# A change to a kernel

A Trainium2 kernel in raw Bass. Each change is traced through the code before it is run; then its result is given, and at the end why.

## The inputs

From the reference program:

~~~python
kernel_name = 'mk_perceiver_d1_seqx_r4_047d55'
~~~

The reference program's inputs, by name, type and shape:

~~~text
x: float32 [2, 64, 512]
ctx_2048: float32 [2, 1024, 512]
mask_BxSxS2_ff0: float32 [2, 64, 1024]
L0_xattn_wq: float32 [512, 512]
L0_xattn_bq: float32 [512]
L0_xattn_wk: float32 [512, 512]
L0_xattn_bk: float32 [512]
L0_xattn_wv: float32 [512, 512]
L0_xattn_bv: float32 [512]
L0_xattn_wo: float32 [512, 512]
L0_xattn_bo: float32 [512]
L0_attn_Wkd: float32 [128, 512]
L0_attn_bkd: float32 [128]
L0_attn_Wqd: float32 [384, 512]
L0_attn_bqd: float32 [384]
L0_attn_Wku: float32 [2048, 128]
L0_attn_bku: float32 [2048]
L0_attn_Wvu: float32 [2048, 128]
L0_attn_bvu: float32 [2048]
L0_attn_Wqu: float32 [2048, 384]
L0_attn_bqu: float32 [2048]
L0_attn_Wkr: float32 [1024, 512]
L0_attn_bkr: float32 [1024]
L0_attn_Wqr: float32 [1024, 384]
L0_attn_bqr: float32 [1024]
L0_attn_Wo: float32 [512, 2048]
L0_attn_bo: float32 [512]
L0_ffn_gate_w: float32 [16, 512]
L0_ffn_gate_b: float32 [16]
L0_ffn_w1_shared: float32 [512, 352]
L0_ffn_w2_shared: float32 [352, 512]
L0_ffn_w3_shared: float32 [512, 352]
L0_ffn_w1_routed: float32 [16, 512, 352]
L0_ffn_w2_routed: float32 [16, 352, 512]
L0_ffn_w3_routed: float32 [16, 512, 352]
~~~

## The kernel

This version passes the check below. Parts that the changes do not touch are left out, as marked.

~~~python
from contextlib import ExitStack
import concourse.bass as bass
from concourse import mybir
F32 = mybir.dt.float32
F32R = mybir.dt.float32r
BF16 = mybir.dt.bfloat16
ALU = mybir.AluOpType
ACT = mybir.ActivationFunctionType
AX = mybir.AxisListType
P = 128
B, S, D = 2, 64, 512
KEYS = 1024
KT = D // P
XH, XD = 16, 32
NPAIR = XH // 2
H, DH, DR = 16, 128, 64
DQ = 384
QT = DQ // P
HG = 4
NE, TOPK, FH = 16, 4, 352
FT = 3
FP = FT * P
CH = 512
ITEM = 2048
RAW = 3
ERAW = 4
QMAX, QEPS = 127.0, 1e-8
ROUND = 1.5 * 2.0 ** 23
NEG = -1e30
X_SCALE = XD ** -0.5
M_SCALE = (DH + DR) ** -0.5
W13 = 2 * KT * FH
W2 = FT * D
def build(nc, a, out):
    ctx = ExitStack()
    with ctx:
        def sb(name, shape, dt=F32):
            return ctx.enter_context(nc.sbuf_tensor(name, shape, dt))
        def sem(name):
            return ctx.enter_context(nc.semaphore(name))
        raw = sb("raw", [P, RAW, ITEM])
        area = sb("area", [P, 17408])
        hl = sb("hl", [P, 2 * (W13 + W2) * 2], F32R)
        kbuf = area[:, 0:4096].rearrange("p (g k) -> p g k", g=4)
        vbuf = [area[:, 4096 * (1 + b):4096 * (2 + b)].rearrange("p (t n) -> p t n", t=8) for b in range(B)]
# ... lines 46 to 51 left out
        EW = W13 + W2
        raws = raw[:, :, :].rearrange("p r n -> p (r n)")
        slots = [area[:, EW * i:EW * (i + 1)] for i in range(3)] + [raws[:, 0:EW]]
        eraw13 = [t[:, 0:W13] for t in slots]
        eraw2 = [t[:, W13:EW] for t in slots]
        qT = area[:, 9216:11264].rearrange("p (h t) -> p h t", h=H)
        kT = area[:, 11264:13312].rearrange("p (h t) -> p h t", h=H)
# ... lines 59 to 61 left out
        def pair(base):
            return [hl[:, base:base + ITEM], hl[:, base + ITEM:base + 2 * ITEM]]
# ... lines 64 to 66 left out
        def halves_of(g, lo_, hi_):
            return [hl[:, (2 * (1 - g) + i) * EW + lo_:(2 * (1 - g) + i) * EW + hi_] for i in range(2)]
        e13 = [halves_of(g, 0, W13) for g in range(2)]
        e2 = [halves_of(g, W13, EW) for g in range(2)]
        x = sb("x", [P, D])
        y = sb("y", [P, D])
# ... lines 73 to 113 left out
        stage = [y[:, :], ob[:, :]]
        h1c = [tmp[:, 0:FH], ob[:, 0:FH]]
        vv = [mask[:, 0:FH], mask[:, 512:512 + FH]]
        h3 = [qd[:, 0:FP], qd[:, 512:512 + FP]]
        hT = [t[:, 0:FT, :] for t in cT]
        proj = [ctx.enter_context(nc.psum_tensor(f"proj{i}", [P, 512], F32)) for i in range(2)]
        sps = ctx.enter_context(nc.psum_tensor("sps", [P, 1024], F32))
        tps = [ctx.enter_context(nc.psum_tensor(f"tps{i}", [P, 512], F32)) for i in range(2)]
        pvp = ctx.enter_context(nc.psum_tensor("pvp", [P, 512], F32))
        misc = ctx.enter_context(nc.psum_tensor("misc", [P, 512], F32))
# ... lines 124 to 126 left out
        wop = tps[0]
        h2p = [sps[:, 0:FH], sps[:, 512:512 + FH]]
        raw_in = [sem(f"raw_in{i}") for i in range(RAW)]
        hi_done, lo_done, hi_dve, lo_pool = sem("hi_done"), sem("lo_done"), sem("hi_by_dve"), sem("lo_by_pool")
# ... lines 131 to 159 left out
        pad_ready, tri_ready, qr_zero = sem("pad_ready"), sem("tri_ready"), sem("qr_zero")
        e13_in = [sem(f"e13_in{g}") for g in range(ERAW)]
        e2_in = [sem(f"e2_in{g}") for g in range(ERAW)]
        f_hi13, f_lo13, f_hi2, f_lo2 = sem("f_hi13"), sem("f_lo13"), sem("f_hi2"), sem("f_lo2")
        f_h1, f_h2, f_h1c, f_v, f_silu, f_h3 = sem("f_h1_mm"), sem("f_h2_mm"), sem("f_h1_copied"), sem("f_product"), sem("f_silu"), sem("f_h3")
        f_t, f_thi, f_tlo, f_out = sem("f_t_mm"), sem("f_t_hi"), sem("f_t_lo"), sem("f_out_mm")
        res_ready, out_done = sem("result_ready"), sem("out_done")
        stream = [(a["wk"], ITEM), (a["ctx"][0], ITEM), (a["wv"], ITEM)] + [(a["ctx"][c], ITEM) for c in (1, 2, 3)]
        N_X = len(stream)
# ... lines 169 to 174 left out
        CTX_Q = [1, 3, 4, 5]
        WD_Q, WKR_Q, WQR_Q, WKU_Q, WVU_Q, WQU_Q, WOM_Q = 6, 7, 9, 11, 12, 13, 17
        HI_DVE, LO_POOL = WOM_Q + 2, (WOM_Q + 1, WOM_Q + 2, WOM_Q + 3)
        def hi_count(q):
            return q + 1 - (q > HI_DVE)
        def split_at(q):
            if q in LO_POOL:
                return lo_pool, LO_POOL.index(q) + 1
            return lo_done, q + 1 - sum(p < q for p in LO_POOL)
# ... lines 184 to 200 left out
        def rows(v):
            return v.partition_broadcast(P)
        def e_of(w, e):
            return w[e] if isinstance(e, int) else w[bass.ds(e, 1)].rearrange("e d n -> (e d) n")
        @block.sync
        def _(sp):
            def item(q):
                if q >= RAW:
                    sp.wait_ge(lo_done, q - RAW + 1)
                sp.dma_start(raw[:, q % RAW, 0:stream[q][1]], stream[q][0]).then_inc(raw_in[q % RAW], 16)
            def expert(s, w1, w3, w2):
                sp.dma_start(eraw13[s][:, 0:KT * FH], w1.rearrange("(p k) n -> p (k n)", k=KT)).then_inc(e13_in[s], 16)
                sp.dma_start(eraw13[s][:, KT * FH:W13], w3.rearrange("(p k) n -> p (k n)", k=KT)).then_inc(e13_in[s], 16)
                sp.dma_start(eraw2[s][:, 0:2 * D].rearrange("p (t n) -> p t n", t=2),
                             w2[0:2 * P, :].rearrange("(t p) n -> p t n", p=P)).then_inc(e2_in[s], 16)
                sp.dma_start(eraw2[s][0:FH - 2 * P, 2 * D:3 * D], w2[2 * P:FH, :]).then_inc(e2_in[s], 16)
            def routed(s, n):
                sp.wait_ge(f_lo13, n - ERAW + 1)
                sp.wait_ge(f_lo2, n - ERAW + 1)
                expert(s, *(e_of(a[w], n - 1) for w in ("w1r", "w3r", "w2r")))
            for k in range(KT):
                for q in range(2):
                    c = slice(k * D, (k + 1) * D)
                    done = raw_in[q] if k == KT - 1 else first_in[KT * q + k]
                    sp.dma_start(raw[:, q, c], stream[q][0][:, c]).then_inc(done, 16)
            sp.dma_start(bkT[:, :], a["bkT"]).then_inc(bk_in, 16)
            sp.dma_start(x[:, :], a["x"]).then_inc(x_in, 16)
            item(2)
            sp.dma_start(wq_raw, a["wq"]).then_inc(wq_in, 16)
            sp.dma_start(bias_b[:, :], rows(a["bv"])).then_inc(bv_in, 16)
            item(3)
            sp.dma_start(bias_a[:, :], rows(a["bq"])).then_inc(bq_in, 16)
            sp.dma_start(wo_raw, a["wo"]).then_inc(wo_in, 16)
            item(4)
            sp.dma_start(mask[0:S, :], a["mask"][0:S, :]).then_inc(mask_in, 16)
            sp.dma_start(mask[S:P, :], a["mask"][0:S, :]).then_inc(mask_in, 16)
            item(5)
            sp.dma_start(hbias[:, :, :], a["hbias"]).then_inc(small_in, 16)
            sp.dma_start(gw[:, :, :], a["gw"]).then_inc(small_in, 16)
            sp.dma_start(gb[:, :], rows(a["gb"])).then_inc(small_in, 16)
            sp.dma_start(rope[:, :, :], a["rope"]).then_inc(small_in, 16)
            for q in range(6, 13):
                item(q)
            sp.wait_ge(pad_ready, 2)
            expert(0, a["w1s"], a["w3s"], a["w2s"])
            for q in range(WQU_Q, WOM_Q + 4):
                item(q)
            expert(1, a["w1r"][0], a["w3r"][0], a["w2r"][0])
            sp.wait_ge(pad_ready, 3)
            expert(2, a["w1r"][1], a["w3r"][1], a["w2r"][1])
            sp.wait_ge(pad_ready, 4)
            expert(3, a["w1r"][2], a["w3r"][2], a["w2r"][2])
            with sp.Fori(0, (NE - ERAW) // 4) as i:
                for j in range(4):
                    routed(j, 4 * i + 4 + j)
            routed(0, NE)
            sp.wait_ge(res_ready, 1)
            sp.dma_start(out, x[:, :]).then_inc(out_done, 16)
            sp.wait_ge(out_done, 16)
        def rotate(nceng, eng, t, b, step, base, done):
            tv = t.rearrange("p (h r) -> p h r", h=H)
            bv = b.rearrange("p (h r) -> p h r", h=H)
            half = DR // 2
            nceng.tensor_tensor(bv[:, :, 0:half], tv[:, :, half:DR],
                                rope[:, 1:2, 0:half].to_broadcast([P, H, half]), ALU.mult).then_inc(step, 1)
            nceng.tensor_tensor(bv[:, :, half:DR], tv[:, :, 0:half],
                                rope[:, 1:2, half:DR].to_broadcast([P, H, half]), ALU.mult).then_inc(step, 1)
            eng.wait_ge(step, base + 2)
            nceng.tensor_tensor(tv, tv, rope[:, 0:1, :].to_broadcast([P, H, DR]), ALU.mult).then_inc(step, 1)
            eng.wait_ge(step, base + 3)
            nceng.tensor_tensor(t, t, b, ALU.add).then_inc(done, 1)
        @block.gpsimd
        def _(gp):
            def inverse_deviation(n):
                gp.wait_ge(stats, n + 1)
                nc.gpsimd.tensor_scalar(small[:, 60:61], mv[:, 1:2], 1e-5, None, ALU.add).then_inc(vareps, 1)
                gp.wait_ge(vareps, n + 1)
                nc.gpsimd.tensor_tensor(small[:, 61:62], small[:, 60:61], power[:, :], ALU.pow).then_inc(rstd, 1)
            nc.gpsimd.memset(power[:, :], -0.5).then_inc(consts, 1)
            nc.gpsimd.memset(identb[:, :], 0.0).then_inc(consts, 1)
            nc.gpsimd.memset(ident[:, :], 0.0).then_inc(consts, 1)
            nc.gpsimd.memset(ones[:, :], 1.0).then_inc(consts, 1)
            gp.wait_ge(consts, 4)
            for m in (identb, ident):
                gp.affine_select(out=m[:, :], in_=m[:, :], compare_op=ALU.not_equal, fill=1.0, base=0,
                                 pattern=[[-1, P]], channel_multiplier=1).then_inc(consts, 1)
            inverse_deviation(0)
            nc.gpsimd.memset(qd[:, :], 0.0).then_inc(consts, 1)
            nc.gpsimd.memset(cmask[:, :], 0.0).then_inc(consts, 1)
            gp.wait_ge(consts, 8)
            gp.affine_select(out=cmask[:, :], in_=cmask[:, :], compare_op=ALU.is_ge, fill=NEG, base=0,
                             pattern=[[-1, P]], channel_multiplier=1).then_inc(consts, 1)
            gp.wait_ge(consts, 9)
            nc.gpsimd.memset(cmask[S:P, 0:S], NEG).then_inc(consts, 1)
            gp.wait_ge(consts, 10)
            gp.wait_ge(q_ready, 1)
            gp.dma_start(bias_a[:, :], rows(a["bo"])).then_inc(bo_in, 16)
            gp.wait_ge(s_red, NPAIR)
            gp.dma_start(mask[0:S, :], a["mask"][S:P, :]).then_inc(mask1_in, 16)
            gp.dma_start(mask[S:P, :], a["mask"][S:P, :]).then_inc(mask1_in, 16)
            gp.wait_ge(v_out, 16)
            gp.dma_start(bias_b[:, :], rows(a["bd"])).then_inc(bd_in, 16)
            gp.wait_ge(x_bias, 1)
            gp.dma_start(bias_a[:, :], rows(a["bom"])).then_inc(bom_in, 16)
            gp.wait_ge(pv_mm, 2 * NPAIR)
            for i in range(2):
                nc.gpsimd.memset(eraw2[i][96:P, 2 * D:3 * D], 0.0).then_inc(pad_ready, 1)
            gp.wait_ge(pad_ready, 2)
            gp.wait_ge(q_mm, 2)
            gp.dma_start(brope[:, 0:1024], rows(a["bkr"])).then_inc(brope_in, 16)
            gp.dma_start(brope[:, 1024:2048], rows(a["bqr"])).then_inc(brope_in, 16)
            inverse_deviation(1)
            gp.wait_ge(krn_r, 2)
            gp.wait_ge(small_in, 64)
            gp.wait_ge(s_mm, 2 * NPAIR)
            rotate(nc.gpsimd, gp, krn, qd[:, 0:1024], ropek_step, 0, kr_roped)
            gp.wait_ge(qrn_r, 2)
            rotate(nc.gpsimd, gp, qrn, qd[:, 1024:2048], ropeq_step, 0, qr_roped)
            gp.wait_ge(qr_roped, 1)
            nc.gpsimd.memset(qd[DR:P, 1024:2048], 0.0).then_inc(qr_zero, 1)
            gp.wait_ge(qr_zero, 1)
            gp.wait_ge(qrT_mm, 2)
            nc.gpsimd.memset(qrn[0:DR, :], 0.0).then_inc(qr_zero2, 1)
            gp.wait_ge(qr_zero2, 1)
            def lo(q, made, count):
                gp.wait_ge(made, count)
                nc.gpsimd.tensor_tensor(where[q][1][:, :], raw[:, q % RAW, :], where[q][0][:, :], ALU.subtract).then_inc(lo_pool, 1)
            lo(LO_POOL[0], hi_done, hi_count(LO_POOL[0]))
            gp.wait_ge(lo_pool, 1)
            gp.wait_ge(ms_mm, 4)
            nc.gpsimd.memset(eraw2[2][96:P, 2 * D:3 * D], 0.0).then_inc(pad_ready, 1)
            gp.wait_ge(pad_ready, 3)
            lo(LO_POOL[1], hi_dve, 1)
            gp.wait_ge(lo_pool, 2)
            lo(LO_POOL[2], hi_done, hi_count(LO_POOL[2]))
            gp.wait_ge(ma_mm, 4)
            gp.wait_ge(lo_pool, 3)
            nc.gpsimd.memset(tri, 1.0).then_inc(tri_ready, 1)
            gp.wait_ge(tri_ready, 1)
            gp.affine_select(out=tri, in_=tri, compare_op=ALU.is_gt, fill=0.0, base=0,
                             pattern=[[1, NE], [-1, NE]], channel_multiplier=0).then_inc(tri_ready, 1)
            gp.wait_ge(*split_at(len(stream) - 1))
            gp.wait_ge(tri_ready, 2)
            nc.gpsimd.memset(eraw2[3][96:P, 2 * D:3 * D], 0.0).then_inc(pad_ready, 1)
            gp.wait_ge(pad_ready, 4)
            inverse_deviation(2)
            def lo2(n, g, s):
                gp.wait_ge(f_hi2, n + 1)
                nc.gpsimd.tensor_tensor(e2[g][1], eraw2[s], e2[g][0], ALU.subtract).then_inc(f_lo2, 1)
            for n in range(3):
                lo2(n, n % 2, n % ERAW)
            with gp.Fori(0, (NE - 4) // 4) as i:
                for j in range(4):
                    lo2(4 * i + 3 + j, (3 + j) % 2, (3 + j) % ERAW)
            for n in (NE - 1, NE):
                lo2(n, n % 2, n % ERAW)
        @block.scalar
        def _(act):
            def copy(o, i):
                return nc.scalar.activation(o, i, ACT.Copy)
            def slot_free(q):
                before = [p for p in range(q) if order[p] == order[q]]
                if before:
                    act.wait_ge(*freed[before[-1]])
            def hi(q):
                w = stream[q][1]
                act.wait_ge(raw_in[q % RAW], 16 * (q // RAW + 1))
                slot_free(q)
                copy(where[q][0][:, 0:w], raw[:, q % RAW, 0:w]).then_inc(hi_done, 1)
            def k_evac(n):
                _, c, g = parts[n]
                act.wait_ge(proj_mm, n + 1)
                nc.scalar.activation(kbuf[:, g, (c % 2) * CH:(c % 2 + 1) * CH], proj[n % 2][:, :], ACT.Identity,
                                     bias=bkT[:, g:g + 1]).then_inc(k_out, 1)
            ks = [n for n, p in enumerate(parts) if p[0] == "K"]
            for k in range(KT):
                for q in range(2):
                    c = slice(k * D, (k + 1) * D)
                    act.wait_ge(raw_in[q] if k == KT - 1 else first_in[KT * q + k], 16)
                    copy(where[q][0][:, c], raw[:, q, c]).then_inc(hi_done if k == KT - 1 else hi_first, 1)
            act.wait_ge(bk_in, 16)
            k_evac(ks[0])
            hi(2)
            k_evac(ks[1])
            k_evac(ks[2])
            k_evac(ks[3])
            hi(3)
            def wT_evac(dst, n):
                for k2 in range(2):
                    act.wait_ge(wT_mm, 2 * n + k2 + 1)
                    copy(dst[:, 2 * k2:2 * k2 + 2, :].rearrange("p k n -> p (k n)"), tps[k2][:, :].bitcast(BF16)).then_inc(wT_ready, 1)
            hi(4)
            for n in ks[4:8]:
                k_evac(n)
            wT_evac(wqT, 0)
            hi(5)
            wT_evac(woT, 1)
            def exp_pair(w):
                act.wait_ge(nm_ready, w + 1)
                s = sbuf[:, w % 3, :]
                nc.scalar.activation(s, s, ACT.Exp, bias=nmax[:, 16 + w:17 + w], accum_out=rsum[:, w:w + 1]).then_inc(e_done, 1)
            def pt_evac(w):
                act.wait_ge(t_mm, 2 * w + 1)
                if w >= 2:
                    act.wait_ge(pv_mm, w - 1)
                copy(ptbuf[:, w % 2, 0:512], tps[0][:, :]).then_inc(pt_a, 1)
            kq = list(ks[8:])
            for u in range(NPAIR):
                exp_pair(u)
                if u:
                    k_evac(kq.pop(0))
                if u >= 2:
                    pt_evac(u - 2)
            k_evac(kq.pop(0))
            pt_evac(NPAIR - 2)
            pt_evac(NPAIR - 1)
            exp_pair(NPAIR)
            for u in range(1, NPAIR):
                w = NPAIR + u
                exp_pair(w)
                pt_evac(w - 1)
                if u in (1, 3, 5, 6):
                    hi(6 + (1, 3, 5, 6).index(u))
            pt_evac(2 * NPAIR - 1)
            def yT_hi(n):
                act.wait_ge(yT_mm, n)
                copy(yT[0][:, :, :].rearrange("p k t -> p (k t)"), misc[:, :]).then_inc(yTh_r, 1)
            yT_hi(1)
            hi(10)
            act.wait_ge(cT_mm, 1)
            copy(cT[0][:, :, :].rearrange("p k t -> p (k t)"), misc[:, :]).then_inc(cTh_r, 1)
            hi(11)
            hi(12)
            hi(13)
            def up_stage(n):
                act.wait_ge(up_mm, n + 1)
                if n >= 2:
                    act.wait_ge(up_t, n - 1)
                copy(stage[n % 2], up_ps[n % 2]).then_inc(up_nat, 1)
            def value_evac(j):
                act.wait_ge(vu_mm, j + 1)
                copy(vm[:, 4 * j:4 * j + 4, :].rearrange("p h d -> p (h d)"), proj[j % 2][:, :]).then_inc(vu_out, 1)
            for j in range(4):
                up_stage(j)
            value_evac(0)
            value_evac(1)
            hi(14)
            value_evac(2)
            value_evac(3)
            hi(15)
            up_stage(4)
            for j in range(2):
                act.wait_ge(krT_mm, j + 1)
                copy(krT[:, 4 * j:4 * j + 4, :].rearrange("p j t -> p (j t)"), proj[j][:, :]).then_inc(krT_r, 1)
            hi(16)
            up_stage(5)
            act.wait_ge(qrT_mm, 2)
            act.wait_ge(qr_zero, 1)
            for j in range(2):
                for e in range(2):
                    rr = slice(DR * e, DR * (e + 1))
                    copy(qrT[e][rr, 4 * j:4 * j + 4, :].rearrange("p j t -> p (j t)"), proj[j][rr, :]).then_inc(qrT_r, 1)
            up_stage(6)
            hi(17)
            def latent_exp(g):
                act.wait_ge(mneg, g + 1)
                for i in range(HG):
                    t = pg[g][:, P * i:P * (i + 1)]
                    nc.scalar.activation(t, t, ACT.Exp, bias=mst[:, 16 + HG * g + i:17 + HG * g + i], scale=M_SCALE,
                                         accum_out=mst[:, 32 + HG * g + i:33 + HG * g + i]).then_inc(me_done, 1)
            def latent_pT(g):
                act.wait_ge(mt_mm, g + 1)
                if g >= 2:
                    act.wait_ge(ma_mm, g - 1)
                copy(ptg[g % 2], ptp[g % 2]).then_inc(mt_r, 1)
            def attn_hi(g):
                act.wait_ge(ma_mm, g + 1)
                for i in range(HG):
                    h = HG * g + i
                    nc.scalar.activation(attnT[0][:, h, :], proj[g % 2][:, P * i:P * (i + 1)], ACT.Identity,
                                         bias=hbias[:, 2, h:h + 1]).then_inc(ma_hi, 1)
# ... lines 482 to 494 left out
            def hi13(n, g, s, turn, half):
                if half == 0:
                    act.wait_ge(e13_in[s], 32 * (turn + 1))
                    if not isinstance(n, int) or n >= 2:
                        act.wait_ge(f_h2, n - 1)
                c = slice(half * KT * FH, (half + 1) * KT * FH)
                copy(e13[g][0][:, c], eraw13[s][:, c]).then_inc(f_hi13, 1)
            def hi2(n, g, s, turn):
                act.wait_ge(e2_in[s], 32 * (turn + 1))
                if not isinstance(n, int) or n >= 2:
                    act.wait_ge(f_out, n - 1)
                copy(e2[g][0], eraw2[s]).then_inc(f_hi2, 1)
            def silu(m, g):
                act.wait_ge(f_v, m)
                nc.scalar.activation(vv[g], vv[g], ACT.Silu).then_inc(f_silu, 1)
            def t_hi(m):
                act.wait_ge(f_t, m + 1)
                copy(hT[0].rearrange("p k t -> p (k t)"), tps[0][:, 0:FP]).then_inc(f_thi, 1)
            def h1_copy(n, g, func=ACT.Copy):
                act.wait_ge(f_h1, n + 1)
                if not isinstance(n, int) or n >= 2:
                    act.wait_ge(f_h3, n - 1)
                nc.scalar.activation(h1c[g], proj[g][:, 0:FH], func).then_inc(f_h1c, 1)
            def step(n, g, s, turn, turn_next, last=False):
                if not isinstance(n, int) or n >= 2:
                    silu(n - 1, 1 - g)
                if not last:
                    hi13(n + 1, 1 - g, (s + 1) % ERAW, turn_next, 0)
                if last:
                    hi2(n, g, s, turn)
                t_hi(n - 1)
                if not last:
                    hi13(n + 1, 1 - g, (s + 1) % ERAW, turn_next, 1)
                h1_copy(n, g)
                if not last:
                    hi2(n, g, s, turn)
# ... lines 531 to 543 left out
            with act.Fori(0, (NE - 4) // 4) as i:
                for j in range(4):
                    step(4 * i + 3 + j, (3 + j) % 2, (3 + j) % ERAW, i if j == 0 else i + 1, i + 1)
            step(NE - 1, 1, 3, 3, 4)
            step(NE, 0, 0, 4, 0, last=True)
# ... lines 549 to 551 left out
        def _(v):
            count = [0]
            def link(ins):
                count[0] += 1
                ins.then_inc(dve, 1)
                v.wait_ge(dve, count[0])
            def lo(q):
                w = stream[q][1]
                dst = where[q]
                v.wait_ge(hi_done, hi_count(q))
                nc.vector.tensor_tensor(dst[1][:, 0:w], raw[:, q % RAW, 0:w], dst[0][:, 0:w], ALU.subtract).then_inc(lo_done, 1)
            def v_evac(n):
                _, c, t = parts[n]
                v.wait_ge(proj_mm, n + 1)
                nc.vector.tensor_tensor(vbuf[c // 2][:, (c % 2) * 4 + t, :], proj[n % 2][:, :], bias_b[:, :],
                                        ALU.add).then_inc(v_out, 1)
            def layer_norm(n):
                link(nc.vector.bn_stats(st[:, 0:6], x[:, :]))
                nc.vector.bn_aggr(mv[:, :], st[:, 0:6]).then_inc(stats, 1)
                normalise(n)
            def normalise(n):
                v.wait_ge(rstd, n + 1)
                nc.vector.tensor_scalar(y[:, :], x[:, :], mv[:, 0:1], small[:, 61:62], ALU.subtract, ALU.mult).then_inc(y_ready, 1)
                v.wait_ge(y_ready, n + 1)
            def scales(src, amax, s, rs):
                if src is not None:
                    link(nc.vector.tensor_reduce(amax, src, AX.X, ALU.max, apply_absolute_value=True))
                link(nc.vector.tensor_scalar(s, amax, 1.0 / QMAX, QEPS, ALU.mult, ALU.max))
                link(nc.vector.reciprocal(rs, s))
            def quantise_rows(src, n):
                scales(src if n == 0 else None, small[:, 32:33], small[:, 33 + n:34 + n], small[:, 35:36])
                link(nc.vector.tensor_scalar(tmp[:, :], src, small[:, 35:36], QMAX, ALU.mult, ALU.min))
                link(nc.vector.tensor_scalar(tmp[:, :], tmp[:, :], -QMAX, ROUND, ALU.max, ALU.add))
                nc.vector.tensor_scalar(xq[:, :], tmp[:, :], ROUND, None, ALU.subtract).then_inc(xq_ready, 1)
            def scale_weights(src, n, loaded):
                v.wait_ge(loaded, 16)
                scales(src, small[:, 16 * n:16 * n + 4], small[:, 16 * n + 4:16 * n + 8], small[:, 16 * n + 8:16 * n + 12])
                for t in range(4):
                    link(nc.vector.tensor_scalar(src[:, t, :], src[:, t, :], small[:, 16 * n + 8 + t:16 * n + 9 + t],
                                                 QMAX, ALU.mult, ALU.min))
            def round_weights(src, dst, done):
                link(nc.vector.tensor_scalar(src, src, -QMAX, ROUND, ALU.max, ALU.add))
                nc.vector.tensor_scalar(dst, src, ROUND, None, ALU.subtract).then_inc(done, 1)
            def scale_row(n):
                for t in range(4):
                    nc.vector.tensor_scalar(dg[:, t, :], ident[:, :], small[:, 16 * n + 4 + t:16 * n + 5 + t], None,
                                            ALU.mult).then_inc(diag, 1)
            def xqT_copy(n):
                v.wait_ge(xqT_mm, n + 1)
                nc.vector.tensor_copy(xqT[:, :], misc[:, 0:256].bitcast(BF16)).then_inc(xqT_ready, 1)
            def take_row(n):
                v.wait_ge(sw_mm, n + 1)
                nc.vector.tensor_copy(swrow[:, :], misc[:, :]).then_inc(sw_row, 1)
            def dequantise(n):
                v.wait_ge(sw_row, n + 1)
                v.wait_ge(q_mm, n + 1)
                link(nc.vector.scalar_tensor_tensor(tmp[:, :], misc[:, :], small[:, 33 + n:34 + n], swrow[:, :], ALU.mult, ALU.mult))
            for k in range(KT):
                for q in range(2):
                    c = slice(k * D, (k + 1) * D)
                    if k == KT - 1:
                        v.wait_ge(hi_done, q + 1)
                    else:
                        v.wait_ge(hi_first, 2 * k + q + 1)
                    nc.vector.tensor_tensor(where[q][1][:, c], raw[:, q, c], where[q][0][:, c],
                                            ALU.subtract).then_inc(lo_done if k == KT - 1 else lo_first, 1)
            v.wait_ge(x_in, 16)
            layer_norm(0)
# ... lines 620 to 647 left out
            for r in range(4):
                rr = slice(XD * r, XD * (r + 1))
                for b in range(B):
                    dst = qdv[rr, b, :, :].rearrange("p (g two) q -> p g two q", two=2)[:, :, r // 2, (r % 2) * S:(r % 2 + 1) * S]
                    nc.vector.tensor_scalar(dst, mv4[rr, :, b, :], X_SCALE, None, ALU.mult).then_inc(qd_ready, 1)
            def reduce_pair(w):
                v.wait_ge(s_mm, w + 1)
                v.wait_ge((mask_in, mask1_in)[w // NPAIR], 32)
                if w >= 3:
                    v.wait_ge(t_mm, 2 * (w - 2))
                nc.vector.tensor_tensor_reduce(sbuf[:, w % 3, :], sps[:, :], mask[:, :], 1.0, -3e38, ALU.add, ALU.max,
                                               accum_out=nmax[:, w:w + 1]).then_inc(s_red, 1)
                v.wait_ge(s_red, w + 1)
                nc.vector.tensor_scalar(nmax[:, 16 + w:17 + w], nmax[:, w:w + 1], -1.0, None, ALU.mult).then_inc(nm_ready, 1)
            def pt_evac(w):
                v.wait_ge(t_mm, 2 * w + 2)
                if w >= 2:
                    v.wait_ge(pv_mm, w - 1)
                nc.vector.tensor_copy(ptbuf[:, w % 2, 512:1024], tps[1][:, :]).then_inc(pt_d, 1)
            def attend_out(b, j0, j1):
                c = slice(b * NPAIR + j0, b * NPAIR + j1)
                r = slice(16 + b * NPAIR + j0, 16 + b * NPAIR + j1)
                v.wait_ge(e_done, b * NPAIR + j1)
                link(nc.vector.reciprocal(rsum[:, r], rsum[:, c]))
# ... lines 672 to 674 left out
                for t in range(2):
                    rr = slice(S * t, S * (t + 1))
                    nc.vector.tensor_tensor(o4[S * b:S * (b + 1), j0:j1, t, :], pv4[rr, j0:j1, t, :],
                                            rsum[rr, r].unsqueeze(2).to_broadcast([S, j1 - j0, XD]),
# ... lines 679 to 719 left out
            def yT_lo(n):
                v.wait_ge(yTh_r, n)
                nc.vector.tensor_tensor(yT[1][:, :, :].rearrange("p k t -> p (k t)"), misc[:, :],
                                        yT[0][:, :, :].rearrange("p k t -> p (k t)"), ALU.subtract).then_inc(yTl_r, 1)
            yT_lo(1)
            v.wait_ge(down_mm, 1)
# ... lines 726 to 729 left out
            nc.vector.tensor_tensor(cT[1][:, :, :].rearrange("p k t -> p (k t)"), misc[:, :],
                                    cT[0][:, :, :].rearrange("p k t -> p (k t)"), ALU.subtract).then_inc(cTl_r, 1)
            v.wait_ge(brope_in, 32)
            for j in range(2):
# ... lines 734 to 739 left out
                nc.vector.tensor_tensor(qrn[:, 512 * j:512 * (j + 1)], sps[:, 512 * j:512 * (j + 1)],
                                        brope[:, 1024 + 512 * j:1024 + 512 * (j + 1)], ALU.add).then_inc(qrn_r, 1)
                if j == 0:
                    lo(12)
            def up_evac(n, dst, which):
                v.wait_ge(up_t, n + 1)
                j = n % 4
                nc.vector.tensor_tensor(dst[:, 4 * j:4 * j + 4, :], tps[n % 2][:, :].rearrange("p (h t) -> p h t", h=4),
                                        hbias[:, which, 4 * j:4 * j + 4].unsqueeze(2).to_broadcast([P, 4, P]),
                                        ALU.add).then_inc(up_out, 1)
            v.wait_ge(small_in, 64)
            up_evac(0, kT, 0)
            up_evac(1, kT, 0)
            lo(13)
            up_evac(2, kT, 0)
            up_evac(3, kT, 0)
            lo(14)
            lo(15)
            v.wait_ge(bom_in, 16)
            nc.vector.tensor_tensor(x[:, :], x[:, :], bias_a[:, :], ALU.add).then_inc(x_bias, 1)
            up_evac(4, qT, 1)
            lo(16)
            up_evac(5, qT, 1)
            v.wait_ge(consts, 10)
            def latent_mask(g):
                v.wait_ge(ms_mm, g + 1)
                for i in range(HG):
                    c = slice(P * i, P * (i + 1))
                    nc.vector.tensor_tensor_reduce(pg[g][:, c], sgp[g][:, c], cmask[:, :], 1.0, -3e38, ALU.add, ALU.max,
                                                   accum_out=mst[:, HG * g + i:HG * g + i + 1]).then_inc(mmax, 1)
                v.wait_ge(mmax, HG * (g + 1))
                nc.vector.tensor_scalar(mst[:, 16 + HG * g:16 + HG * (g + 1)], mst[:, HG * g:HG * (g + 1)], -M_SCALE, None,
                                        ALU.mult).then_inc(mneg, 1)
            def latent_norm(g):
                v.wait_ge(me_done, HG * (g + 1))
                r = mst[:, 32 + HG * g:32 + HG * (g + 1)]
                link(nc.vector.reciprocal(r, r))
                pgv = pg[g].rearrange("p (h k) -> p h k", h=HG)
                nc.vector.tensor_tensor(pgv, pgv, r.unsqueeze(2).to_broadcast([P, HG, P]), ALU.mult).then_inc(mp_r, 1)
            def attn_hi(g):
                v.wait_ge(ma_mm, g + 1)
                nc.vector.tensor_tensor(attnT[0][:, HG * g:HG * (g + 1), :], proj[g % 2][:, :].rearrange("p (h t) -> p h t", h=HG),
                                        hbias[:, 2, HG * g:HG * (g + 1)].unsqueeze(2).to_broadcast([P, HG, P]),
                                        ALU.add).then_inc(ma_hi_dve, 1)
            def attn_lo(g):
                v.wait_ge(*((ma_hi_dve, g // 2 + 1) if g % 2 else (ma_hi, HG * (g // 2 + 1))))
                for i in range(HG):
                    h = HG * g + i
                    nc.vector.scalar_tensor_tensor(attnT[1][:, h, :], proj[g % 2][:, P * i:P * (i + 1)], hbias[:, 2, h:h + 1],
                                                   attnT[0][:, h, :], ALU.add, ALU.subtract).then_inc(ma_lo, 1)
            def lo13(n, g, s, half):
                v.wait_ge(f_hi13, 2 * n + 1 + half)
                c = slice(half * KT * FH, (half + 1) * KT * FH)
                nc.vector.tensor_tensor(e13[g][1][:, c], eraw13[s][:, c], e13[g][0][:, c], ALU.subtract)\
                    .then_inc(f_lo13h if half == 0 else f_lo13, 1)
            latent_mask(0)
            lo(17)
            latent_norm(0)
            up_evac(6, qT, 1)
            latent_mask(1)
            up_evac(7, qT, 1)
            v.wait_ge(raw_in[HI_DVE % RAW], 16 * (HI_DVE // RAW + 1))
            v.wait_ge(*freed[max(p for p in range(HI_DVE) if order[p] == order[HI_DVE])])
            nc.vector.tensor_copy(where[HI_DVE][0][:, :], raw[:, HI_DVE % RAW, :]).then_inc(hi_dve, 1)
            latent_mask(2)
            latent_norm(1)
            attn_lo(0)
            latent_mask(3)
            latent_norm(2)
            latent_norm(3)
            attn_hi(1)
            attn_lo(1)
            attn_lo(2)
            attn_hi(3)
            attn_lo(3)
            lo13(0, 0, 0, 0)
            v.wait_ge(wo_mm, 4)
            v.wait_ge(x_bias, 2)
            link(nc.vector.tensor_tensor(x[:, :], wop[:, :], x[:, :], ALU.add))
            link(nc.vector.bn_stats(st[:, 0:6], x[:, :]))
            nc.vector.bn_aggr(mv[:, :], st[:, 0:6]).then_inc(stats, 1)
            normalise(2)
            lo13(0, 0, 0, 1)
            yT_lo(2)
            nc.vector.tensor_copy(tmp[:, :], misc[:, :]).then_inc(yT32, 1)
            lo13(1, 1, 1, 0)
            def compare():
                v.wait_ge(gate_e, 1)
                link(nc.vector.tensor_scalar(lg[:, 1, :], lg[:, 0, :], 1.0, None, ALU.add))
                link(nc.vector.reciprocal(lg[:, 2, :], lg[:, 1, :]))
                link(nc.vector.tensor_tensor(lg[:, 3, :], lg[:, 2, :], gb[:, :], ALU.add))
                other = lg[:, 3, :].unsqueeze(1).to_broadcast([P, NE, NE])
                own = lg[:, 3, :].unsqueeze(2).to_broadcast([P, NE, NE])
                link(nc.vector.tensor_tensor(rk[:, 0, :, :], other, own, ALU.is_gt))
                link(nc.vector.tensor_tensor(rk[:, 1, :, :], other, own, ALU.is_equal))
                v.wait_ge(tri_ready, 2)
                link(nc.vector.tensor_tensor(rk[:, 1, :, :], rk[:, 1, :, :], tri, ALU.mult))
            def choose():
                link(nc.vector.tensor_tensor(rk[:, 0, :, :], rk[:, 0, :, :], rk[:, 1, :, :], ALU.add))
                link(nc.vector.tensor_reduce(lg[:, 4, :], rk[:, 0, :, :], AX.X, ALU.add))
                link(nc.vector.tensor_scalar(lg[:, 5, :], lg[:, 4, :], float(TOPK), None, ALU.is_lt))
                link(nc.vector.tensor_tensor(lg[:, 4, :], lg[:, 5, :], lg[:, 3, :], ALU.mult))
                link(nc.vector.tensor_reduce(small[:, 52:53], lg[:, 4, :], AX.X, ALU.add))
                link(nc.vector.reciprocal(small[:, 53:54], small[:, 52:53]))
                link(nc.vector.tensor_scalar(probs[:, :], lg[:, 4, :], small[:, 53:54], None, ALU.mult))
            for g in range(2):
                nc.vector.memset(h3[g][:, FH:FP], 0.0).then_inc(padded, 1)
            def product(m, g, out_t, done):
                v.wait_ge(f_h1c, m + 1)
                v.wait_ge(f_h2, m + 1)
                nc.vector.tensor_tensor(out_t, h1c[g], h2p[g], ALU.mult).then_inc(done, 1)
            def weigh(m, g):
                v.wait_ge(f_silu, m)
                if not isinstance(m, int) or m >= 2:
                    v.wait_ge(f_t, m - 1)
                col = probs[:, m - 1:m] if isinstance(m, int) else probs[:, bass.ds(m - 1, 1)]
                nc.vector.tensor_scalar(h3[g][:, 0:FH], vv[g], col, None, ALU.mult).then_inc(f_h3, 1)
            def t_lo(m):
                v.wait_ge(f_thi, m + 1)
                nc.vector.tensor_tensor(hT[1].rearrange("p k t -> p (k t)"), tps[0][:, 0:FP],
                                        hT[0].rearrange("p k t -> p (k t)"), ALU.subtract).then_inc(f_tlo, 1)
            def step(n, g, s):
                lo13(n + 1, 1 - g, (s + 1) % ERAW, 0)
                t_lo(n - 1)
                product(n, g, vv[g], f_v)
                lo13(n + 1, 1 - g, (s + 1) % ERAW, 1)
                weigh(n, g)
            compare()
            v.wait_ge(padded, 2)
            product(0, 0, h3[0][:, 0:FH], f_h3)
            lo13(1, 1, 1, 1)
            choose()
            t_lo(0)
            product(1, 1, vv[1], f_v)
            lo13(2, 0, 2, 0)
            weigh(1, 1)
            lo13(2, 0, 2, 1)
            step(2, 0, 2)
            with v.Fori(0, (NE - 4) // 4) as i:
                for j in range(4):
                    step(4 * i + 3 + j, (3 + j) % 2, (3 + j) % ERAW)
            step(NE - 1, 1, 3)
            t_lo(NE - 1)
            product(NE, 0, vv[0], f_v)
            weigh(NE, 0)
            t_lo(NE)
            v.wait_ge(f_out, NE + 1)
            nc.vector.tensor_tensor(x[:, :], pvp[:, :], x[:, :], ALU.add).then_inc(res_ready, 1)
        @block.tensor
        def _(pe):
            def mm3(o, w, m, start, stop):
                nc.tensor.matmul(o, w[0], m[0], start=start, stop=False)
                nc.tensor.matmul(o, w[1], m[0], start=False, stop=False)
                return nc.tensor.matmul(o, w[0], m[1], start=False, stop=stop)
            def mm3_late_lo(o, ws, ms, turn):
                for k, (w, m) in enumerate(zip(ws, ms)):
                    nc.tensor.matmul(o, w[0], m[0], start=k == 0, stop=False)
                    nc.tensor.matmul(o, w[0], m[1], start=False, stop=False)
                pe.wait_ge(yTl_r, turn)
                for k, (w, m) in enumerate(zip(ws, ms)):
                    last = nc.tensor.matmul(o, w[1], m[0], start=False, stop=k == len(ws) - 1)
                return last
            def split(hl2, f):
                return [f(t) for t in hl2]
            def wait_item(q):
                pe.wait_ge(*split_at(q))
            def ktile(t, k, lo_, hi_, n):
                return t[:, k * n + lo_:k * n + hi_]
            def evacuated(n):
                if n >= 2:
                    m = n - 2
                    if parts[m][0] == "K":
                        pe.wait_ge(k_out, k_before[m])
                    else:
                        pe.wait_ge(v_out, v_before[m])
            def part(n):
                kind, c, j = parts[n]
                slot = where[CTX_Q[c]]
                evacuated(n)
                if n:
                    wait_item(CTX_Q[c])
                if kind == "V":
                    wait_item(2)
                for k in range(KT):
                    if n == 0 and k < KT - 1:
                        pe.wait_ge(lo_first, 2 * (k + 1))
                    elif n == 0:
                        wait_item(1)
                    if kind == "K":
                        w = split(wk_hl, lambda t: ktile(t, k, P * j, P * (j + 1), D))
                        m = split(slot, lambda t: ktile(t, k, 0, CH, CH))
                    else:
                        w = split(slot, lambda t: ktile(t, k, P * j, P * (j + 1), CH))
                        m = split(wv_hl, lambda t: ktile(t, k, 0, D, D))
                    last = mm3(proj[n % 2][:, :], w, m, k == 0, k == KT - 1)
                last.then_inc(proj_mm, 1)
            def keep_warm(bank, n):
                for _ in range(n):
                    nc.tensor.matmul(bank[:, 0:P], ones[:, :], ones[:, :], start=True, stop=True)
            def x_transposes(n):
                pe.wait_ge(xq_ready, n + 1)
                o = misc[:, 0:256].bitcast(BF16)
                for k in range(KT):
                    last = nc.tensor.transpose(o[:, P * k:P * (k + 1)], xq[:, P * k:P * (k + 1)], identb[:, :])
                last.then_inc(xqT_mm, 1)
            def w_transposes(src, n, ready):
                pe.wait_ge(ready, 1)
                if n:
                    pe.wait_ge(wT_ready, 2 * n)
                for k2 in range(2):
                    o = tps[k2][:, :].bitcast(BF16)
                    for k in range(2):
                        for t in range(4):
                            last = nc.tensor.transpose(o[:, D * k + P * t:D * k + P * (t + 1)],
                                                       src[:, t, P * (2 * k2 + k):P * (2 * k2 + k + 1)], identb[:, :])
                    last.then_inc(wT_mm, 1)
            def row_of_scales(n):
                pe.wait_ge(diag, 4 * (n + 1))
                nc.tensor.matmul(misc[:, :], ones[:, :], dg[:, :, :].rearrange("p t n -> p (t n)"), start=True, stop=True).then_inc(sw_mm, 1)
            def integer_product(w, n):
                pe.wait_ge(sw_row, n + 1)
                pe.wait_ge(xqT_ready, n + 1)
                pe.wait_ge(wT_ready, 2 * (n + 1))
                for k in range(KT):
                    last = nc.tensor.matmul(misc[:, :], xqT[:, P * k:P * (k + 1)], w[:, k, :], start=(k == 0), stop=(k == KT - 1))
                last.then_inc(q_mm, 1)
            for n in range(0, 8):
                part(n)
            pe.wait_ge(consts, 6)
            x_transposes(0)
            for n in range(8, 12):
                part(n)
            pe.wait_ge(xqT_ready, 1)
            row_of_scales(0)
            w_transposes(wq_int, 0, wq_q)
            for n in range(12, 14):
                part(n)
            integer_product(wqT, 0)
            for n in range(14, 16):
                part(n)
            pe.wait_ge(q_ready, 1)
            for k in range(4):
                last = nc.tensor.transpose(misc[:, P * k:P * (k + 1)], tmp[:, P * k:P * (k + 1)], ident[:, :])
            last.then_inc(qT_mm, 1)
            w_transposes(wo_int, 1, wo_q)
            def scores(w):
                b, u = w // NPAIR, w % NPAIR
                if w:
                    pe.wait_ge(s_red, w)
                for c in range(2):
                    last = nc.tensor.matmul(sps[:, CH * c:CH * (c + 1)], qdv[:, b, u, :], kbuf[:, u // 2, CH * c:CH * (c + 1)],
                                            start=True, stop=True)
                last.then_inc(s_mm, 1)
            def p_transposes(w):
                pe.wait_ge(e_done, w + 1)
                for c in range(2):
                    if w:
                        pe.wait_ge((pt_a, pt_d)[c], w)
                    for t in range(4):
                        last = nc.tensor.transpose(tps[c][:, P * t:P * (t + 1)],
                                                   sbuf[:, w % 3, CH * c + P * t:CH * c + P * (t + 1)], ident[:, :])
                    last.then_inc(t_mm, 1)
            def values(w):
                b, u = w // NPAIR, w % NPAIR
                if w == NPAIR:
                    pe.wait_ge(o_done, 2)
                pe.wait_ge(pt_a, w + 1)
                for t in range(8):
                    if t == 4:
                        pe.wait_ge(pt_d, w + 1)
                    last = nc.tensor.matmul(pvp[:, 64 * u:64 * (u + 1)], ptbuf[:, w % 2, P * t:P * (t + 1)],
                                            vbuf[b][:, t, 64 * u:64 * (u + 1)], start=(t == 0), stop=(t == 7))
                last.then_inc(pv_mm, 1)
# ... lines 1013 to 1054 left out
            def y_transposes(n):
                pe.wait_ge(y_ready, n + 1)
                yv = y[:, :].rearrange("t (p k) -> t k p", k=KT)
                for k in range(KT):
                    last = nc.tensor.transpose(misc[:, P * k:P * (k + 1)], yv[:, k, :], ident[:, :])
                last.then_inc(yT_mm, 1)
# ... lines 1061 to 1087 left out
            def up_transposes(n):
                pe.wait_ge(up_nat, n + 1)
                if n >= 2:
                    pe.wait_ge(up_out, n - 1)
                for t in range(4):
                    last = nc.tensor.transpose(tps[n % 2][:, P * t:P * (t + 1)], stage[n % 2][:, P * t:P * (t + 1)], ident[:, :])
                last.then_inc(up_t, 1)
# ... lines 1095 to 1112 left out
            def query_up(j):
                q = WQU_Q + j
                wait_item(q)
                pe.wait_ge(up_nat, j + 3)
                for k in range(QT):
                    last = mm3(up_ps[j % 2], split(cT, lambda t: t[:, 1 + k, :]),
                               split(where[q], lambda t: ktile(t, k, 0, 512, 512)), k == 0, k == QT - 1)
                last.then_inc(up_mm, 1)
            def rope_transposes(t4, done):
                for i in range(2):
                    for t in range(4):
                        last = nc.tensor.transpose(proj[i][:, P * t:P * (t + 1)], t4[:, 512 * i + P * t:512 * i + P * (t + 1)], ident[:, :])
                    last.then_inc(done, 1)
# ... lines 1126 to 1136 left out
            def latent_scores(g):
                pe.wait_ge(up_out, 5 + g)
                for i in range(HG):
                    h = HG * g + i
                    o = sgp[g][:, P * i:P * (i + 1)]
                    nc.tensor.matmul(o, qT[:, h, :], kT[:, h, :], start=True, stop=False)
                    last = nc.tensor.matmul(o, qrT[h % 2][:, h // 2, :], krT[:, h // 2, :], start=False, stop=True)
                last.then_inc(ms_mm, 1)
            def latent_transposes(g):
                pe.wait_ge(mp_r, g + 1)
                if g >= 2:
                    pe.wait_ge(mt_r, g - 1)
                for i in range(HG):
                    last = nc.tensor.transpose(ptp[g % 2][:, P * i:P * (i + 1)], pg[g][:, P * i:P * (i + 1)], ident[:, :])
                last.then_inc(mt_mm, 1)
            def latent_values(g):
                pe.wait_ge(mt_r, g + 1)
                if g >= 2:
                    pe.wait_ge(ma_lo, HG * (g - 1))
                for i in range(HG):
                    last = nc.tensor.matmul(proj[g % 2][:, P * i:P * (i + 1)], vm[:, HG * g + i, :], ptg[g % 2][:, P * i:P * (i + 1)],
                                            start=True, stop=True)
                last.then_inc(ma_mm, 1)
            def latent_out(g):
                q = WOM_Q + g
                wait_item(q)
                pe.wait_ge(ma_lo, HG * (g + 1))
                for i in range(HG):
                    h = HG * g + i
                    last = mm3(wop[:, :], split(attnT, lambda t: t[:, h, :]), split(where[q], lambda t: ktile(t, i, 0, D, D)),
                               h == 0, h == H - 1)
                last.then_inc(wo_mm, 1)
# ... lines 1169 to 1194 left out
            def up(n, g, half):
                if half == 0:
                    pe.wait_ge(f_lo13h, n + 1)
                else:
                    pe.wait_ge(f_lo13, n + 1)
                if not isinstance(n, int) or n >= 2:
                    pe.wait_ge(f_h1c if half == 0 else f_h3, n - 1)
                o = proj[g][:, 0:FH] if half == 0 else h2p[g]
                base = half * KT * FH
                for k in range(KT):
                    last = mm3(o, split(yT, lambda t: t[:, k, :]),
                               split(e13[g], lambda t: t[:, base + k * FH:base + (k + 1) * FH]), k == 0, k == KT - 1)
                last.then_inc(f_h1 if half == 0 else f_h2, 1)
            def h_transposes(m, g):
                pe.wait_ge(f_h3, m + 1)
                if not isinstance(m, int) or m >= 1:
                    pe.wait_ge(f_tlo, m)
                for t in range(FT):
                    last = nc.tensor.transpose(tps[0][:, P * t:P * (t + 1)], h3[g][:, P * t:P * (t + 1)], ident[:, :])
                last.then_inc(f_t, 1)
            def down(m, g, start=False, stop=False):
                pe.wait_ge(f_thi, m + 1)
                pe.wait_ge(f_lo2, m + 1)
                for i in range(2):
                    for t in range(FT):
                        nc.tensor.matmul(pvp[:, :], hT[0][:, t, :], e2[g][i][:, D * t:D * (t + 1)],
                                         start=start and i == 0 and t == 0, stop=False)
                pe.wait_ge(f_tlo, m + 1)
                for t in range(FT):
                    last = nc.tensor.matmul(pvp[:, :], hT[1][:, t, :], e2[g][0][:, D * t:D * (t + 1)],
                                            start=False, stop=stop and t == FT - 1)
                last.then_inc(f_out, 1)
            def step(n, g, start=False):
                up(n, g, 0)
                h_transposes(n - 1, 1 - g)
                up(n, g, 1)
                down(n - 1, 1 - g, start=start)
            pe.wait_ge(yTh_r, 2)
            pe.wait_ge(f_lo13h, 1)
            mm3_late_lo(proj[0][:, 0:FH], [split(yT, lambda t: t[:, k, :]) for k in range(KT)],
                        [split(e13[0], lambda t: t[:, k * FH:(k + 1) * FH]) for k in range(KT)], 2).then_inc(f_h1, 1)
            pe.wait_ge(yT32, 1)
            for k in range(KT):
# ... lines 1238 to 1249 left out
def perceiver_block(nc, inputs, out):
    build(nc, inputs, out)
def kernel(**inputs):
# ... lines 1253 to 1258 left out
    def tiles(w, k, j):
        n = w.shape[1] // j
        return f(w.reshape(k, 128, j, n).transpose(2, 1, 0, 3)).reshape(j, 128, k * n)
    def halves(w):
        return f(w.reshape(128, 4, 2, 512).transpose(2, 0, 1, 3)).reshape(2, 128, 2048)
# ... lines 1264 to 1294 left out
    for name, v in arrays.items():
        v = f(v)
        feeds[f"in_{name}"] = v
        aps[name] = nc.dram_tensor(f"in_{name}", v.shape, _mybir.dt.from_np(v.dtype), kind="ExternalInput").ap()
    out = nc.dram_tensor("out", (128, 512), _mybir.dt.float32, kind="ExternalOutput").ap()
# ... lines 1300 to 1303 left out
~~~

## The check

Each version is built for the chip and then run in the instruction-level simulator with its race detector on. The run must end, and the outputs must be finite and agree with the reference within bounds. A version can fail by a data race, a semaphore race, a deadlock, NaN or inf, wrong values, a read of memory that it has not written, or a refusal by the build. The simulator fills memory that was never written with NaN and refuses most reads of bytes that still belong to an earlier tile. The race detector takes semaphore waits and drains, with what follows from them, as order. Queue order serves between TensorE's matmuls and transposes, except in the row-tile case below; on another engine it does not order a compute instruction's write after an earlier compute instruction's read, whatever the distance. It also counts as data races, when nothing orders them, two engines on one PSUM bank and 32-partition quadrant, reads included; two matmuls from different row tiles of one tiling mode into one bank and quadrant; and two Pool instructions in which different Q7 cores both read or both write the same 16 partitions, the cores being counted from each operand's start partition. A wait on an engine's compute instruction covers its earlier compute instructions. Most reads of SBUF or PSUM bytes last written under another tensor's name are refused, padding included.

## Change 1, to the kernel above

~~~diff
--- before.py
+++ after.py
@@ -347,8 +347,12 @@
             def lo2(n, g, s):
                 gp.wait_ge(f_hi2, n + 1)
                 nc.gpsimd.tensor_tensor(e2[g][1], eraw2[s], e2[g][0], ALU.subtract).then_inc(f_lo2, 1)
-            for n in range(3):
-                lo2(n, n % 2, n % ERAW)
+            lo2(0, 0, 0)
+            gp.wait_ge(f_hi13, 4)
+            c = slice(KT * FH, W13)
+            nc.gpsimd.tensor_tensor(e13[1][1][:, c], eraw13[1][:, c], e13[1][0][:, c], ALU.subtract).then_inc(f_lo13, 1)
+            lo2(1, 1, 1)
+            lo2(2, 0, 2)
             with gp.Fori(0, (NE - 4) // 4) as i:
                 for j in range(4):
                     lo2(4 * i + 3 + j, (3 + j) % 2, (3 + j) % ERAW)
@@ -867,13 +871,13 @@
             compare()
             v.wait_ge(padded, 2)
             product(0, 0, h3[0][:, 0:FH], f_h3)
-            lo13(1, 1, 1, 1)
             choose()
             t_lo(0)
+            lo13(2, 0, 2, 0)
             product(1, 1, vv[1], f_v)
-            lo13(2, 0, 2, 0)
+            v.wait_ge(f_lo13, 2)
+            lo13(2, 0, 2, 1)
             weigh(1, 1)
-            lo13(2, 0, 2, 1)
             step(2, 0, 2)
             with v.Fori(0, (NE - 4) // 4) as i:
                 for j in range(4):
~~~

### Trace

1. The diff, in order.
- Pool, `lo2` prologue: the three-trip loop is unrolled. Between `lo2(0, 0, 0)` and `lo2(1, 1, 1)` Pool gains `gp.wait_ge(f_hi13, 4)` and a subtract that writes `e13[1][1][:, c]`, reads `eraw13[1]` and `e13[1][0]`, and increments `f_lo13`.
- Vector: `lo13(1, 1, 1, 1)` goes. `lo13(2, 0, 2, 0)` moves ahead of `product(1, ...)`. A `v.wait_ge(f_lo13, 2)` appears, and `lo13(2, 0, 2, 1)` moves ahead of `weigh(1, 1)`.

2. Is the new subtract the same arithmetic? KT*FH = 1408 and W13 = 2816, so c = 1408:2816, which is `lo13` with half = 1. Expert 1 has g = 1 and slot 1. All operands are SBUF, and Pool's `lo2` already subtracts F32 minus F32R halves into F32R. The operand form is legal, and the removed write is replaced byte for byte.

3. Are its inputs ready? `f_hi13` counts two per expert, so 4 means both ACT halves of expert 1. ACT waited `e13_in[s], 32` before the first half, so the wait carries both DMA arrival and the high part.

4. Could the destination still belong to attention weights? EW = 4352, so `e13[1][1]` from 1408 is hl 5760:7168. Pool passed `inverse_deviation(2)`, which waits `stats` at 3. Vector raised that after `v.wait_ge(wo_mm, 4)`, so all `latent_out` reads and earlier Vector writes are behind. Pool's own `lo` writes are behind `gp.wait_ge(lo_pool, 3)`. Closed for the printed users of hl.

5. `f_lo13` now has two incrementers: can a wait for 1 be met by Pool? Vector's first increment is `lo13(0, 0, 0, 1)`, before `yT_lo(2)` and `yT32`. Pool's needs `f_hi13` at 4 and `f_hi2` at 1, both from ACT. The ACT prologue order is in left-out lines 531 to 543. The gate exponential and `h1_copy(0)` both depend on Vector work after that first increment: `mm3_late_lo` waits `yTl_r` at 2 before `f_h1`. An ACT half 1 or `hi2(0)` issued behind either is ordered. Vector consumed half 1 only after `compare()` and `product(0)`, which fits that placement but does not prove it. No printed line shows the opposite order.

6. Can a wait for 2 or 3 be confused? Vector contributes 1, Pool 1, and `v.wait_ge(f_lo13, 2)` holds Vector's next increment. So 2 means both parties, 3 means expert 2 done. PE `up(1, 1, 1)` waits 2 and `up(2, 0, 1)` waits 3. From expert 2 to NE = 16 Vector alone increments in order, ending at 17.

7. Does the reload of slot 1 lose cover? `routed(1, 5)` waits `f_lo13` at 2 and `f_lo2` at 2. Formerly the Vector increment also covered the half-0 read `lo13(1, 1, 1, 0)`; Pool's does not. But `f_lo2` at 2 needs `hi2(1)` on ACT. In the printed `step` shape that follows `h1_copy`, which waits `f_h1` at 2; PE's `up(1, 1, 0)` waits `f_lo13h` at 2, Vector's half-0 subtract. `t_hi(0)` gives a second path through `f_h3`. Covered if expert 1 uses that shape.

8. Do the moved Vector lines deadlock? `lo13(2, 0, 2, 0)` needs `f_hi13` at 5; ACT needs `f_h2` at 1, already required by `product(0)`. `product(1)` needs `f_h2` at 2, hence Pool's increment, hence ACT's half 1 and `lo2(0)`; neither needs `product(1)`. `lo13(2, 0, 2, 1)` needs `f_hi13` at 6, which in `step` precedes `silu(1)`. `weigh(1)` then waits `f_silu` at 1, whose `f_v` is already given. No cycle.

9. Do moved writes run over readers? `e13[0]` low halves were read by `up(0)`; ACT's `f_h2` wait at 1 covers both halves. Later `lo13(3, 1, 3, 1)` overwrites Pool's bytes: ACT waits `f_h2` at 2, after `up(1)` read them. A middle trip, n = 7, and the last, n = 16, are untouched.

10. Weighing: counts, bytes and waits agree. The riskiest access is Pool's write with its `f_lo13` increment, closed by `gp.wait_ge(f_hi13, 4)` and `v.wait_ge(f_lo13, 2)`. A semaphore race at value 1 remains possible only through the unseen ACT order. The forecast is a pass.

Verdict before the run: it passes the check (chance of passing: 73 in 100).

### Result

The version failed with a semaphore race.

~~~text
SemaphoreRace: Pool (I-309) increments semaphore 220:f_lo13 from 1 to 2 and is not ordered after SP (I-138)'s wait for it >= 1, which can be met by DVE (I-1248) (incremented it to 1) and also by this update: on hardware the wait may pass after either.
~~~

## Trying a fix

SP's wait for `f_lo13` >= 1 fits `routed(0, 4 * i + 4)` at i = 0. DVE's `lo13(0, 0, 0, 1)` raises 0 to 1; the new Pool subtract raises 1 to 2. Step 5 left their order open. Pool's `stats` wait reaches only Vector's `bn_aggr`, two calls before that increment; `f_hi13` >= 4 and `f_hi2` >= 1 come from ACT, likely ahead of any dependence on it. So Pool may count first. Giving `f_lo13` a second incrementer set this off. Pool must follow DVE's increment. Waiting `f_lo13h` >= 2 supplies that, because `lo13(1, 1, 1, 0)` follows it on Vector; it also restores that slot-1 read to what `f_lo13` >= 2 covers before reload, which `f_lo13` >= 1 would not. The next increment is already held by `v.wait_ge(f_lo13, 2)`.

~~~diff
--- before.py
+++ after.py
@@ -350,4 +350,5 @@
             lo2(0, 0, 0)
             gp.wait_ge(f_hi13, 4)
+            gp.wait_ge(f_lo13h, 2)
             c = slice(KT * FH, W13)
             nc.gpsimd.tensor_tensor(e13[1][1][:, c], eraw13[1][:, c], e13[1][0][:, c], ALU.subtract).then_inc(f_lo13, 1)
~~~

Pool's increment now follows Vector's first, so a wait for 1 can be met only by Vector, and 2 means both. Vector reaches `lo13(1, 1, 1, 0)` without Pool's new subtract, and `lo2(0)` precedes the wait, so no cycle appears in printed lines. Vector alone increments `f_lo13h`. The remaining risk is a second fault behind the first, in the moved Vector lines against ACT's left-out order, which the message did not reach. Chance of passing: 88 in 100.

The patched version passed the check.

The run confirms the added order; the patched version was not run on a chip. The patch cures the fault but adds more order than the reported race needs: it was enough that `lo13(0, 0, 0, 1)` came first, and Pool now also waits for `yT_lo(2)`, the `yT32` copy and `lo13(1, 1, 1, 0)`. No run shows that the reload of slot 1 needed this. Where ACT issues these copies stands in left-out lines, but the first report already shows that waiting for them did not order Pool's increment after Vector's.

## Why change 1 failed

On a semaphore raised by 1 at a time, as `f_lo13` is, an increment that a wait did not count is safe only when ordered after the wait or after the increments counted. This rests on the check. Before the change, Vector alone incremented `f_lo13`, in order.

A chip can be harmed (not run): `f_lo2` already stands at 1, so SP could overwrite `eraw13[0]` while Vector reads it. The Trainium skill's architecture page says engines synchronize only through semaphores.

The trace in hindsight. Step 5 asked the right question, "can a wait for 1 be met by Pool?", and then let it go. It took Vector's consumption order as support, though that orders nothing on Pool. The printed guards gave no such order: in `hi13` and `hi2` the consumer wait stands under `n >= 2`, so for n of 0 and 1 those helpers wait only for the DMA semaphores. Pool's own lines held no wait on `f_lo13` or `f_lo13h`.

Step 5 also never named the SP waiter. Step 7 examined `routed(1, 5)`, which waits for 2, and skipped `routed(0, 4)`, whose `sp.wait_ge(f_lo13, n - ERAW + 1)` is a wait for 1. Step 6 holds for counts 2 and 3 but does not bear on 1.

Step 10 named the race at value 1 as possible and still forecast a pass. It also called Pool's increment closed by `gp.wait_ge(f_hi13, 4)` and `v.wait_ge(f_lo13, 2)`, which is false: the first waits on ACT's copies and the second holds back only Vector's following increment. The patched version puts the missing wait on Pool itself.

To carry over. When a change moves one increment of a counting semaphore to a second engine, list every wait at each lower value, those on the engines that issue DMAs included, and check that waits, directly or through other engines, put the new increment after that wait or after the increments it counted.
